# A change to a kernel

A Trainium2 kernel in Tile. Each change is traced through the code before it is run; then its result is given, and at the end why.

## The inputs

From the reference program:

~~~python
kernel_name = 'mk_flamingo_gated_d2_seqx_r4_2cfd16'
~~~

The reference program's inputs, by name, type and shape:

~~~text
x: float32 [4, 512, 512]
ctx_1024: float32 [4, 512, 256]
g_xattn: float32 [2]
g_ffn: float32 [2]
L0_xattn_Wq: float32 [128, 256]
L0_xattn_bq: float32 [128]
L0_xattn_Wk: float32 [128, 256]
L0_xattn_bk: float32 [128]
L0_ffn_Wg: float32 [8, 512, 512]
L0_ffn_Wu: float32 [8, 512, 512]
L0_ffn_Wd: float32 [8, 512, 512]
L0_ffn_Ga: float32 [2, 512, 64]
L0_ffn_Gb: float32 [2, 64, 512]
L0_ffn_Ua: float32 [2, 512, 64]
L0_ffn_Ub: float32 [2, 64, 512]
L0_ffn_Da: float32 [2, 512, 64]
L0_ffn_Db: float32 [2, 64, 512]
L0_ffn_Wr: float32 [512, 8]
L0_ffn_temperature: float32 [1]
L1_xattn_Wq: float32 [512, 512]
L1_xattn_bq: float32 [512]
L1_xattn_Wk: float32 [256, 512]
L1_xattn_bk: float32 [512]
L1_xattn_Wv: float32 [256, 512]
L1_xattn_bv: float32 [512]
L1_xattn_Wkv_dca: float32 [256, 1024]
L1_xattn_bkv_dca: float32 [1024]
L1_xattn_qn_w: float32 [32]
L1_xattn_qn_b: float32 [32]
L1_xattn_kn_w: float32 [32]
L1_xattn_kn_b: float32 [32]
L1_xattn_kn_dca_w: float32 [32]
L1_xattn_kn_dca_b: float32 [32]
L1_xattn_Wo: float32 [512, 512]
L1_xattn_bo: float32 [512]
L1_ffn_rms_weight: float32 [512]
L1_ffn_router_w: float32 [512, 8]
L1_ffn_w_gate: float32 [8, 512, 256]
L1_ffn_w_up: float32 [8, 512, 256]
L1_ffn_w_down: float32 [8, 256, 512]
L1_ffn_sw_gate: float32 [512, 256]
L1_ffn_sw_up: float32 [512, 256]
L1_ffn_sw_down: float32 [256, 512]
~~~

## The kernel

This version passes the check below. Parts that the changes do not touch are left out, as marked.

~~~python
import math
from contextlib import ExitStack
import concourse.bass as bass
import concourse.tile as tile
from concourse import mybir
from concourse.masks import make_identity
from concourse._compat import with_exitstack
FP = mybir.dt.float32
BF = mybir.dt.bfloat16
I32 = mybir.dt.int32
AF = mybir.ActivationFunctionType
ALU = mybir.AluOpType
AX = mybir.AxisListType
PSUM = bass.MemoryType.PSUM
P = 128
B, S, D = 4, 512, 512
NT = B * S // P
NC = D // P
TB = S // P
# ... lines 20 to 22 left out
ZONE_LOW = math.log(GOLDEN_LOWER / (1.0 - GOLDEN_LOWER))
ZONE_HIGH = 2.0**-23
CD = 256
H, HD, DCA = 16, 32, 16
S2 = S - DCA
E1, F1 = 8, 256
SLOTS0 = 5
SLOTS = (2 * B * S + E1 * (P - 1)) // P
# ... lines 31 to 39 stand in the diff
    tc: tile.TileContext,
    x: bass.AP,
    ctx_t: bass.AP,
    dca_t: bass.AP,
    cols: bass.AP,
    rows: bass.AP,
    wq0_t: bass.AP,
    wk0_t: bass.AP,
# ... lines 48 to 69 left out
):
    nc = tc.nc
    const = ctx.enter_context(tc.tile_pool(name="const", bufs=1))
    small = ctx.enter_context(tc.tile_pool(name="small", bufs=4))
    xlnp = tc.alloc_tile_pool(name="xlnp", bufs=2)
    xp = tc.alloc_tile_pool(name="x0", bufs=1)
    x_sb = xp.tile([P, NT, D], FP, tag="x", name="x0_sb")
    phase = []
    def open_psum(name, banks):
        phase[:] = [tc.alloc_tile_pool(name=name, bufs=1, space=PSUM), banks]
    def close_psum():
        phase[0].release()
    def bank(name):
        return phase[0].tile([P, 512], FP, tag="bank", bufs=phase[1], name=name)
    def two_banks(name):
        return phase[0].tile([P, 2, 512], FP, tag="two", bufs=2, name=name)
    open_psum("psum0", 4)
    evacuated = [0]
    def evacuate(dst, src):
        evacuated[0] += 1
        if evacuated[0] % 2:
            nc.scalar.copy(dst, src)
        else:
            nc.vector.tensor_copy(dst, src)
    def load_rows(dst, src):
        nc.sync.dma_start(out=dst, in_=src.rearrange("(c p) f -> p c f", p=P))
    def load_ctx(pool, b):
        t = pool.tile([P, CD // P, S], FP, tag="ctx", name=f"ctx_{b}")
        load_rows(t, ctx_t[b])
        return t
    xT = const.tile([P, NC, B * S], FP, tag="xT", name="xT")
    ident = const.tile([P, P], FP, tag="ident", name="ident")
    make_identity(nc, ident)
    cols_sb = const.tile([P, N_COLS], FP, tag="cols", name="cols_sb")
    gt = const.tile([P, 5], FP, tag="gt", name="gt")
    tg = const.tile([P, 4], FP, tag="tg", name="tg")
# ... lines 106 to 109 left out
    before = const.tile([P, P], BF, tag="before", name="before")
# ... lines 111 to 138 left out
    nc.gpsimd.affine_select(
        before, before, pattern=[[1, P]], compare_op=ALU.is_gt, fill=0.0, base=0, channel_multiplier=-1
    )
    nc.gpsimd.iota(
        lanes, pattern=[[1, P]], base=0, channel_multiplier=0, allow_small_or_imprecise_dtypes=True
    )
    for k, (first, step) in enumerate(((0, 1), (B * S, 1), (-B * S, -1))):
        nc.gpsimd.iota(
            lane[:, k : k + 1],
            pattern=[[0, 1]],
            base=first,
            channel_multiplier=step,
            allow_small_or_imprecise_dtypes=True,
        )
    def rsqrt(src, shape, scale, eps):
        a = small.tile(shape, FP, tag="rs_a", name="rs_a")
        r = small.tile(shape, FP, tag="rs_r", name="rs_r")
        t = small.tile(shape, FP, tag="rs_t", name="rs_t")
        nc.vector.tensor_scalar(a, src, scale, eps, ALU.mult, ALU.add)
        nc.scalar.activation(t, a, AF.Sqrt)
        nc.vector.reciprocal(r, t)
        nc.vector.tensor_tensor(t, r, r, ALU.mult)
        nc.vector.tensor_tensor(t, t, a, ALU.mult)
        nc.vector.tensor_scalar(t, t, -0.5, 1.5, ALU.mult, ALU.add)
        nc.vector.tensor_tensor(r, r, t, ALU.mult)
        return r
    def normed_transposed(b, rms, table=None):
        st = small.tile([P, TB, 6], FP, tag="ln_st", name="ln_st")
        mv = small.tile([P, TB, 2], FP, tag="ln_mv", name="ln_mv")
        for t in range(TB):
            nc.vector.bn_stats(st[:, t, :], x_sb[:, b * TB + t, :])
            nc.vector.bn_aggr(mv[:, t, :], st[:, t, :])
        r = rsqrt(mv[:, :, 1], [P, TB], 1.0, 1e-5)
        if rms:
            ms = small.tile([P, TB], FP, tag="ln_ms", name="ln_ms")
            nc.vector.tensor_tensor(ms, r, r, ALU.mult)
            nc.vector.tensor_tensor(ms, ms, mv[:, :, 1], ALU.mult)
            q = rsqrt(ms, [P, TB], 1.0, 1e-6)
            r2 = small.tile([P, TB], FP, tag="ln_r2", name="ln_r2")
            nc.vector.tensor_tensor(r2, r, q, ALU.mult)
            r = r2
        for t in range(TB):
            i = b * TB + t
            xln = xlnp.tile([P, D], FP, tag="xln", name=f"xln_{i}")
            nc.vector.tensor_scalar(
                xln, x_sb[:, i, :], mv[:, t, 0:1], r[:, t : t + 1], ALU.subtract, ALU.mult
            )
            if table is not None:
                nc.sync.dma_start(out=table[i * P : (i + 1) * P, :D], in_=xln)
            tp = bank(f"xlnT_{i}").rearrange("p (c q) -> p c q", c=NC)
            for c in range(NC):
                nc.tensor.transpose(tp[:, c, :], xln[:, c * P : (c + 1) * P], ident)
            dst = xT[:, :, i * P : (i + 1) * P]
            if rms:
                w = cols_sb[:, C_RMS : C_RMS + NC].unsqueeze(2).to_broadcast([P, NC, P])
                nc.vector.tensor_tensor(dst, tp, w, ALU.mult)
            else:
                evacuate(dst, tp)
    def over_experts(v):
        return v.unsqueeze(2).to_broadcast([P, NT, E0])
    def top_two(pool, v):
        picked = []
        for k in range(2):
            m = pool.tile([P, NT], FP, tag=f"top_m{k}", name=f"top_m{k}")
            nc.vector.tensor_reduce(m, v, AX.X, ALU.max)
            sc = pool.tile([P, NT, E0], FP, tag="top_sc", name="top_sc")
# ... lines 205 to 226 left out
    def places(pool, sel):
# ... lines 228 to 232 left out
        pp = bank("places")[:, :n]
        for w, v, first in ((before, sel, True), (all_ones, run, False)):
            nc.tensor.matmul(
                pp, lhsT=w, rhs=v.rearrange("p i e -> p (i e)"), start=first, stop=not first
# ... lines 237 to 273 left out
    def slot_tiles(sp, tiles, table, total, width, rms):
# ... lines 275 to 284 left out
        def turn(j):
            t = tiles[j]
            tp = bank(f"gotT_{t.name}").rearrange("p (c q) -> p c q", c=NC)
# ... lines 288 to 315 left out
        def turn_mid(j):
            t = tiles[j]
            tp = bank(f"midT_{t.name}")[:, :width].rearrange("p (c q) -> p c q", c=nf)
# ... lines 319 to 322 left out
        def down(j):
            t = tiles[j]
            py = bank(f"y_{t.name}")
            for f in range(nf):
                nc.tensor.matmul(
                    py, lhsT=t.mid_t[:, f, :], rhs=t.down(f), start=(f == 0), stop=(f == nf - 1)
# ... lines 329 to 355 left out
    def load_expert0(e):
        tiles = []
# ... lines 358 to 363 left out
    with tc.tile_pool(name="att0", bufs=2) as wk:
# ... lines 365 to 368 left out
        for b in range(B):
            ctx_sb = ctxs.pop(b)
# ... lines 371 to 373 left out
            for name, w, col in (("q", wq0_sb, C_BQ0), ("k", wk0_sb, C_BK0)):
                pp = bank(f"{name}0p_{b}")
                for c in range(CD // P):
                    nc.tensor.matmul(
                        pp,
                        lhsT=w[:, c, :],
                        rhs=ctx_sb[:, c, :],
                        start=(c == 0),
                        stop=(c == CD // P - 1),
                    )
                t = wk.tile([P, S], FP, tag=name, name=f"{name}0_{b}")
                nc.vector.tensor_scalar(t, pp, cols_sb[:, col : col + 1], None, ALU.add)
                qk.append(t)
            q_t, k_t = qk
            a_t = wk.tile([P, TB, S], FP, tag="a_t", name=f"a_t_{b}")
            for m in range(TB):
                pe = bank(f"e0_{b}_{m}")
                nc.tensor.matmul(
                    pe, lhsT=q_t[:, m * P : (m + 1) * P], rhs=k_t, start=True, stop=True
                )
                nm = small.tile([P, 1], FP, tag="a_nm", name="a_nm")
                nc.vector.tensor_reduce(nm, pe, AX.X, ALU.max, negate=True)
                att = wk.tile([P, S], FP, tag="att", bufs=3, name=f"att_{b}_{m}")
                sm = small.tile([P, 1], FP, tag="a_sm", name="a_sm")
                nc.scalar.activation(att, pe, AF.Exp, bias=nm, accum_out=sm)
                rs = small.tile([P, 1], FP, tag="a_rs", name="a_rs")
                nc.vector.reciprocal(rs, sm)
                nc.vector.tensor_scalar(att, att, rs, None, ALU.mult)
                tp = bank(f"attT_{b}_{m}").rearrange("p (c q) -> p c q", c=TB)
                for c in range(TB):
                    nc.tensor.transpose(tp[:, c, :], att[:, c * P : (c + 1) * P], ident)
                evacuate(a_t[:, :, m * P : (m + 1) * P], tp)
            normed_transposed(b, False)
            for t in range(TB):
                i = b * TB + t
                po = bank(f"xm_{i}")
                for c in range(NC):
                    nc.tensor.matmul(
                        po,
                        lhsT=xT[:, c, i * P : (i + 1) * P],
# ... lines 414 to 417 left out
                nc.vector.scalar_tensor_tensor(
                    x_sb[:, i, :], po, tg[:, 0:1], x_sb[:, i, :], ALU.mult, ALU.add
                )
                nc.sync.dma_start(out=sum0[i * P : (i + 1) * P, :], in_=x_sb[:, i, :])
    att0.close()
    for b in range(B):
        normed_transposed(b, False, table0)
    xp.release()
    att1 = ExitStack()
    wp1 = att1.enter_context(tc.tile_pool(name="wp1", bufs=1))
# ... lines 428 to 437 stand in the diff
        row0 = wk.tile([P, NT, E0], FP, tag="row0", name="row0")
        col0 = wk.tile([P, NT, E0], FP, tag="col0", name="col0")
        idx0 = wk.tile([P, E0, NT], I32, tag="idx0", name="idx0")
        most = wk.tile([P, 1], I32, tag="most", name="most")
        with tc.tile_pool(name="route0", bufs=1) as rp:
            def wide(name):
                return rp.tile([P, NT, E0], FP, tag=name, name=name)
            def thin(name):
                return rp.tile([P, NT], FP, tag=name, name=name)
            def shares(w, name):
                s, rs = thin(f"{name}_s"), thin(f"{name}_r")
                nc.vector.tensor_reduce(s, w, AX.X, ALU.add)
                nc.vector.tensor_scalar(rs, s, 1e-8, None, ALU.max)
                nc.vector.reciprocal(rs, rs)
                nc.vector.tensor_tensor(w, w, over_experts(rs), ALU.mult)
            z = wide("z")
            nc.vector.tensor_scalar(z, router_logits(wr0_sb, "lg0"), rtemp, None, ALU.mult)
            dist = wide("dist")
            nc.scalar.activation(dist, z, AF.Sigmoid)
            nc.vector.tensor_scalar(dist, dist, -GOLDEN_CENTER, None, ALU.add)
            zone, high = wide("zone"), wide("high")
            nc.vector.tensor_scalar(high, dist, -1.0, None, ALU.mult)
            nc.vector.tensor_tensor(dist, dist, high, ALU.max)
            nc.vector.tensor_scalar(zone, z, ZONE_LOW, None, ALU.is_ge)
            nc.vector.tensor_scalar(high, z, ZONE_HIGH, None, ALU.is_le)
            nc.vector.tensor_tensor(zone, zone, high, ALU.mult)
            fb = wide("fb")
            nc.scalar.activation(w0, dist, AF.Exp, scale=-1.0 / 0.1)
            nc.scalar.activation(fb, dist, AF.Exp, scale=-1.0 / 0.3)
            nc.vector.tensor_tensor(w0, w0, zone, ALU.mult)
            none, some = thin("none"), thin("some")
            nc.vector.tensor_reduce(none, w0, AX.X, ALU.add)
# ... lines 470 to 472 left out
            oh1, _, oh2, _ = top_two(rp, dist)
# ... lines 474 to 483 left out
            nc.vector.tensor_scalar(w0, w0, tg[:, 2:3], None, ALU.mult)
            nc.scalar.dma_start(
                out=table0[: B * S, D:].rearrange("(i p) e -> p i e", p=P), in_=w0
# ... lines 487 to 511 left out
        def weights0(pool, e, tiles):
            if e < NL0:
                for w, a_t, bb, name in zip(
                    tiles, (ga_t, ua_t, da_t), (gb, ub, db), ("g", "u", "d")
                ):
                    la = pool.tile([R0, 512], FP, tag="la", bufs=2, name=f"la_{name}_{e}")
                    lb = pool.tile([R0, 512], FP, tag="lb", bufs=2, name=f"lb_{name}_{e}")
                    nc.sync.dma_start(out=la, in_=a_t[e])
                    nc.sync.dma_start(out=lb, in_=bb[e])
                    for c in range(4):
                        pl = bank(f"lora_{name}_{e}_{c}")
# ... lines 523 to 526 left out
            return tiles
        def slots0(pool, e, first, n, name, before_first):
            ready = []
            def weights(a):
                if a == 0:
                    ready.append(before_first())
                wg, wu, wd = ready[0]
                return lambda c: (wg[:, c, :], wu[:, c, :]), lambda f: wd[:, f, :]
            return [
                Slots(
                    f"{name}_{e}_{a}",
                    idx0[:, e, first + a : first + a + 1],
# ... lines 539 to 543 left out
        ahead = {}
        def enter(e):
            mine = ahead.pop(e)
            if e + 1 < E0:
                ahead[e + 1] = weights0(wk, e + 1, load_expert0(e + 1))
# ... lines 549 to 552 left out
        ahead[0] = weights0(wk, 0, first_expert0)
        index0(wk, 1, 0, SLOTS0)
        slot_tiles(
            wk,
            [t for e in range(E0) for t in slots0(wk, e, 0, SLOTS0, "s0", lambda e=e: enter(e))],
            table0,
            sum0,
            F0,
            False,
        )
# ... lines 563 to 576 stand in the diff
            h = width // HD
            s = small.tile([P, NC * H], FP, tag="hn_s", bufs=2, name="hn_s")
            t = t.rearrange("p (h d) -> p h d", d=HD)
            nc.vector.tensor_reduce(s[:n, :h], t, AX.X, ALU.add)
            nc.vector.tensor_scalar(s[:n, :h], s[:n, :h], -1.0 / HD, None, ALU.mult)
            nc.vector.tensor_tensor(
                t, t, s[:n, :h].unsqueeze(2).to_broadcast([n, h, HD]), ALU.add
            )
        def squares(pool, raw, n, var):
            sq = pool.tile([P, D], FP, tag="sq", name="sq")
            nc.scalar.activation(sq[:n], raw, AF.Square)
            nc.vector.tensor_reduce(var, heads(sq[:n]), AX.X, ALU.add)
        def head_scaled(raw, n, r):
            nc.gpsimd.tensor_tensor(
                heads(raw), heads(raw), r.unsqueeze(2).to_broadcast([n, H, HD]), ALU.mult
            )
        def transposed(raw, n, name):
            tp = bank(name).rearrange("p (g q) -> p g q", g=NC)
            for g in range(NC):
                nc.tensor.transpose(tp[:, g, :n], raw[:, g * P : (g + 1) * P], ident[:n, :n])
            return tp
        centred(wq1_sb.rearrange("p c d -> p (c d)"), P, NC * D)
        centred(wk1_sb.rearrange("p c d -> p (c d)"), P, CD // P * D)
        centred(bq_sb, P, D)
        centred(bk_sb, P, D)
        with tc.tile_pool(name="dca", bufs=1) as dp:
            nd = B * DCA
            wd_sb = dp.tile([P, CD // P, 2 * D], FP, tag="wdca", name="wdca_sb")
            yd_sb = dp.tile([P, CD // P, nd], FP, tag="yd", name="yd_sb")
            bd_sb = dp.tile([nd, 2 * D], FP, tag="bd", name="bd_sb")
            load_rows(wd_sb, wkv1)
            load_rows(yd_sb, dca_t)
            nc.sync.dma_start(out=bd_sb, in_=rows[R_DCA : R_DCA + 2 * D].partition_broadcast(nd))
            kd = dp.tile([nd, D], FP, tag="kd", name="kd")
            vd = dp.tile([nd, D], FP, tag="vd", name="vd")
            pd = two_banks("pd")
            for z in range(2):
                for c in range(CD // P):
                    nc.tensor.matmul(
                        pd[:nd, z, :],
                        lhsT=yd_sb[:, c, :],
                        rhs=wd_sb[:, c, z * D : (z + 1) * D],
                        start=(c == 0),
                        stop=(c == CD // P - 1),
                    )
            nc.vector.tensor_tensor(kd, pd[:nd, 0, :], bd_sb[:, 0:D], ALU.add)
            nc.vector.tensor_tensor(vd, pd[:nd, 1, :], bd_sb[:, D : 2 * D], ALU.add)
            centred(kd, nd, D)
            var = dp.tile([nd, H], FP, tag="var", name="var")
            squares(dp, kd, nd, var)
# ... lines 627 to 661 stand in the diff
                index0(wk, e, SLOTS0, NT - SLOTS0)
                slot_tiles(
                    wk,
                    slots0(wk, e, SLOTS0, NT - SLOTS0, "x0", lambda w=w: w),
                    table0,
                    sum0,
                    F0,
                    False,
                )
    ffn0.close()
    xp = ctx.enter_context(tc.tile_pool(name="x1", bufs=1, side="right"))
    x_sb = xp.tile([P, NT, D], FP, tag="x", name="x1_sb")
    for b in range(B):
        nc.sync.dma_start(
            out=x_sb[:, b * TB : (b + 1) * TB, :],
# ... lines 677 to 800 stand in the diff
                nc.vector.tensor_tensor(ed, sd, over_keys(md), ALU.subtract)
                nc.scalar.activation(ed, ed, AF.Exp)
# ... lines 803 to 881 stand in the diff
    for b in range(B):
        normed_transposed(b, True, table1)
    xlnp.release()
    with tc.tile_pool(name="exp1", bufs=1, side="right") as wk:
        wgu = wk.tile([P, E1, NC * 2 * F1], FP, tag="wgu", name="wgu")
        wd = wk.tile([P, E1, F1 // P * D], FP, tag="wd", name="wd")
        idx = wk.tile([P, SLOTS], I32, tag="idx", name="idx")
        owner = wk.tile([P, SLOTS], I32, tag="owner", name="owner")
# ... lines 890 to 892 left out
        for name, src in (("swg", sg1), ("swu", su1), ("swd", sd1)):
            t = shp.tile([P, *((2, 512) if name == "swd" else (4, 256))], FP, tag=name, name=name)
            load_rows(t, src)
            shared.append(t)
# ... lines 897 to 899 left out
        with tc.tile_pool(name="route1", bufs=1) as rp:
# ... lines 901 to 911 left out
            nc.vector.tensor_tensor(p2, m2, m1, ALU.subtract)
            nc.scalar.activation(p2, p2, AF.Exp)
            nc.vector.tensor_scalar(p1, p2, 1.0, None, ALU.add)
            nc.vector.reciprocal(p1, p1)
# ... lines 916 to 919 left out
            nc.vector.tensor_scalar(w1, w1, tg[:, 3:4], None, ALU.mult)
            nc.scalar.dma_start(
                out=table1[: B * S, D:].rearrange("(i p) e -> p i e", p=P), in_=w1
            )
            cnt = rp.tile([P, E1], FP, tag="cnt", name="cnt")
            tiles = rp.tile([P, E1], I32, tag="tiles", name="tiles")
            ends = rp.tile([P, E1], FP, tag="ends", name="ends")
            base = rp.tile([P, E1], FP, tag="base", name="base")
            nc.vector.tensor_scalar(cnt, place[:, NT, :], float(P - 1), None, ALU.add)
            nc.vector.tensor_copy(tiles, cnt)
            nc.vector.tensor_scalar(tiles, tiles, 7, None, ALU.arith_shift_right)
# ... lines 931 to 938 left out
            at = rp.tile([P, NT, E1], FP, tag="at", name="at")
# ... lines 940 to 942 left out
            slot = rp.tile([P, 2, NT], FP, tag="slot", name="slot")
# ... lines 944 to 993 left out
        def shared_down(b, mid):
            for t in range(TB):
                i = b * TB + t
                po = bank(f"po_{i}")
                for f in range(F1 // P):
                    nc.tensor.matmul(
                        po,
# ... lines 1001 to 1005 left out
                nc.vector.scalar_tensor_tensor(
                    x_sb[:, i, :], po, tg[:, 3:4], x_sb[:, i, :], ALU.mult, ALU.add
                )
                nc.sync.dma_start(out=out[i * P : (i + 1) * P, :], in_=x_sb[:, i, :])
        mids = []
        for b in range(B):
            mids.append(shared_up(b))
            if b > 0:
                shared_down(b - 1, mids[b - 1])
        shared_down(B - 1, mids[-1])
        shp.release()
        def slots1(pool, j):
# ... lines 1018 to 1025 left out
            def scale(w):
                t = pool.tile([P, E1 + 1], FP, tag="wt", bufs=4, name=f"wt_{j}")
                nc.vector.tensor_tensor(t[:, :E1], w, owners[:, j, :], ALU.mult)
                nc.vector.tensor_reduce(t[:, E1:], t[:, :E1], AX.X, ALU.add)
                return t[:, E1:]
            return Slots(f"s1_{j}", idx[:, j : j + 1], weights, scale)
        with tc.tile_pool(name="slots1", bufs=1) as sp:
            slot_tiles(sp, [slots1(sp, j) for j in range(SLOTS)], table1, out, F1, True)
    close_psum()
def kernel(**inputs):
    import numpy as np
    import concourse.bacc as bacc
    from concourse.bass_utils import run_bass_kernel_spmd
    f = {k: np.asarray(v) for k, v in inputs.items()}
    a0, m0, a1, m1 = "L0_xattn_", "L0_ffn_", "L1_xattn_", "L1_ffn_"
    def swapped(v):
        return np.ascontiguousarray(np.swapaxes(v, -1, -2))
    ctx_t = swapped(f["ctx_1024"])
    cols = [f[a0 + "bq"], f[a0 + "bk"]]
    cols += [
        np.tile(f[a1 + n], P // HD)
# ... lines 1047 to 1055 stand in the diff
        "x": f["x"],
        "ctx_t": ctx_t,
        "dca_t": np.ascontiguousarray(
            ctx_t[:, :, S2:].transpose(1, 0, 2).reshape(CD, B * DCA)
        ),
        "cols": np.ascontiguousarray(np.stack(cols, axis=1)),
        "rows": np.concatenate(rows),
        "wq0_t": swapped(f[a0 + "Wq"]),
# ... lines 1064 to 1074 left out
        "wq1": f[a1 + "Wq"],
        "wk1": wkv[:, :, 0].reshape(CD, D),
        "wv1": wkv[:, :, 1].reshape(CD, D),
        "wkv1": f[a1 + "Wkv_dca"],
        "wo1": f[a1 + "Wo"],
        "wr1": f[m1 + "router_w"],
        "wgu1": np.stack(
            [f[m1 + n].reshape(E1, NC, P, F1) for n in ("w_gate", "w_up")], axis=3
        ).transpose(0, 2, 1, 3, 4).reshape(E1, P, NC * 2 * F1),
        "wd1": f[m1 + "w_down"].reshape(E1, F1 // P, P, D).transpose(0, 2, 1, 3).reshape(E1, P, F1 // P * D),
# ... lines 1085 to 1090 left out
    for name, a in arrays.items():
        a = np.ascontiguousarray(a)
        in_map[f"in_{name}"] = a
        args.append(
            nc.dram_tensor(f"in_{name}", a.shape, mybir.dt.from_np(a.dtype), kind="ExternalInput").ap()
        )
    args.append(nc.dram_tensor("out", (ROWS, D), FP, kind="ExternalOutput").ap())
# ... lines 1098 to 1100 left out
    return r.results[0]["out"][: B * S].reshape(B, S, D)
~~~

## The check

Each version is built for the chip and then run in the instruction-level simulator with its race detector on. The run must end, and the outputs must be finite and agree with the reference within bounds. A version can fail by a data race, a semaphore race, a deadlock, NaN or inf, wrong values, a read of memory that it has not written, or a refusal by the build. The simulator fills memory that was never written with NaN and refuses most reads of bytes that still belong to an earlier tile. Tile gives a tile its slot at its first write; tiles of one tag take their slots in the order in which the code first writes them, while other ready work may be reordered; a deadlock over slots is found when the kernel is built. The race detector takes semaphore waits and drains, with what follows from them, as order. Queue order serves between TensorE's matmuls and transposes, except in the row-tile case below; on another engine it does not order a compute instruction's write after an earlier compute instruction's read, whatever the distance. It also counts as data races, when nothing orders them, two engines on one PSUM bank and 32-partition quadrant, reads included; two matmuls from different row tiles of one tiling mode into one bank and quadrant; and two Pool instructions in which different Q7 cores both read or both write the same 16 partitions, the cores being counted from each operand's start partition. A wait on an engine's compute instruction covers its earlier compute instructions. Most reads of SBUF or PSUM bytes last written under another tensor's name are refused, padding included.

## Change 1, to the kernel above

~~~diff
--- before.py
+++ after.py
@@ -31,9 +31,10 @@
 ROWS = B * S + P
 WIDE = D + E1
 C_BQ0, C_BK0, C_QW, C_QB, C_KW, C_KB, C_DW, C_DB, C_RMS = range(9)
-N_COLS = C_RMS + NC
-R_BQ, R_BK, R_BV, R_BO, R_DCA, R_G = 0, D, 2 * D, 3 * D, 4 * D, 6 * D
-N_ROWS = 6 * D + 5
+C_BV = C_RMS + NC
+N_COLS = C_BV + NC
+R_BQ, R_BK, R_BO, R_DCA, R_G = 0, D, 2 * D, 3 * D, 5 * D
+N_ROWS = 5 * D + 5
 @with_exitstack
 def kernel_body(
     ctx: ExitStack,
@@ -428,10 +429,10 @@
     wq1_sb = wp1.tile([P, NC, D], FP, tag="wq1", name="wq1_sb")
     wk1_sb = wp1.tile([P, CD // P, D], FP, tag="wk1", name="wk1_sb")
     wv1_sb = wp1.tile([P, CD // P, D], FP, tag="wv1", name="wv1_sb")
-    rows_sb = wp1.tile([P, 4 * D], FP, tag="rows", name="rows_sb")
-    kd_bd = wp1.tile([P, B, NC, 4 * DCA + 4], FP, tag="kd_bd", name="kd_bd")
-    vd_bd = wp1.tile([P, B, NC, 4 * DCA], FP, tag="vd_bd", name="vd_bd")
-    qcols = wp1.tile([P, 2], FP, tag="qcols", name="qcols")
+    rows_sb = wp1.tile([P, 3 * D], FP, tag="rows", name="rows_sb")
+    kd_bd = wp1.tile([P, B, NC, 4 * DCA], FP, tag="kd_bd", name="kd_bd")
+    vd_bd = wp1.tile([P, B, D], FP, tag="vd_bd", name="vd_bd")
+    qcols = wp1.tile([P, 4], FP, tag="qcols", name="qcols")
     ones = wp1.tile([P, HD], FP, tag="ones", name="ones")
     with tc.tile_pool(name="exp0", bufs=1) as wk:
         w0 = wk.tile([P, NT, E0], FP, tag="w0", name="w0")
@@ -563,14 +564,18 @@
         load_rows(wq1_sb, wq1)
         load_rows(wk1_sb, wk1)
         load_rows(wv1_sb, wv1)
-        nc.sync.dma_start(out=rows_sb, in_=rows[0 : 4 * D].partition_broadcast(P))
+        nc.sync.dma_start(out=rows_sb, in_=rows[0 : 3 * D].partition_broadcast(P))
         bq_sb = rows_sb[:, R_BQ : R_BQ + D]
         bk_sb = rows_sb[:, R_BK : R_BK + D]
-        bv_sb = rows_sb[:, R_BV : R_BV + D]
         bo_sb = rows_sb[:, R_BO : R_BO + D]
         nc.gpsimd.memset(ones, 1.0)
         nc.vector.tensor_scalar(bo_sb, bo_sb, tg[:, 1:2], None, ALU.mult)
-        nc.vector.tensor_scalar(qcols, cols_sb[:, C_QW : C_QB + 1], HD**-0.5, None, ALU.mult)
+        nc.vector.tensor_scalar(
+            qcols[:, 2:4], cols_sb[:, C_QW : C_QB + 1], HD**-0.5, None, ALU.mult
+        )
+        nc.vector.tensor_scalar(
+            qcols[:, 0:2], qcols[:, 2:4], cols_sb[:, C_KW : C_KW + 1], None, ALU.mult
+        )
         def heads(t):
             return t.rearrange("p (h d) -> p h d", d=HD)
         def centred(t, n, width):
@@ -627,35 +632,45 @@
             r = rsqrt(var, [nd, H], 1.0 / HD, 1e-6)
             head_scaled(kd, nd, r)
             nc.gpsimd.memset(kd_bd, 0.0)
-            nc.gpsimd.memset(vd_bd, 0.0)
-            bw = dp.tile([P, 1], FP, tag="bw", name="bw")
-            nc.vector.tensor_tensor(
-                bw, cols_sb[:, C_KB : C_KB + 1], cols_sb[:, C_KW : C_KW + 1], ALU.subtract
-            )
-            nc.vector.tensor_scalar(bw, bw, 1.0 / HD, None, ALU.mult)
-            for name, raw, dst in (("kdT", kd, kd_bd), ("vdT", vd, vd_bd)):
-                tp = transposed(raw, nd, name)[:, :, :nd].rearrange("p g (b k) -> p b g k", k=DCA)
-                for j in range(4):
-                    rs = slice(j * HD, (j + 1) * HD)
-                    for b in range(B):
-                        to = dst[rs, b, :, j * DCA : (j + 1) * DCA]
-                        if dst is kd_bd:
-                            nc.vector.tensor_scalar(
-                                to,
-                                tp[rs, b],
-                                cols_sb[rs, C_DW : C_DW + 1],
-                                cols_sb[rs, C_DB : C_DB + 1],
-                                ALU.mult,
-                                ALU.add,
-                            )
-                        else:
-                            nc.vector.tensor_copy(to, tp[rs, b])
+            tp = transposed(kd, nd, "kdT")[:, :, :nd].rearrange("p g (b k) -> p b g k", k=DCA)
             for j in range(4):
                 rs = slice(j * HD, (j + 1) * HD)
                 for b in range(B):
-                    nc.vector.tensor_copy(
-                        kd_bd[rs, b, :, 4 * DCA + j], bw[rs].to_broadcast([HD, NC])
+                    nc.vector.tensor_scalar(
+                        kd_bd[rs, b, :, j * DCA : (j + 1) * DCA],
+                        tp[rs, b],
+                        cols_sb[rs, C_DW : C_DW + 1],
+                        cols_sb[rs, C_DB : C_DB + 1],
+                        ALU.mult,
+                        ALU.add,
                     )
+            pick = dp.tile([nd, B, P], FP, tag="pick", name="pick")
+            nc.gpsimd.memset(pick, 1.0)
+            nc.gpsimd.affine_select(
+                pick.rearrange("p b q -> p (b q)"),
+                pick.rearrange("p b q -> p (b q)"),
+                pattern=[[-DCA, B], [0, P // DCA], [-1, DCA]],
+                compare_op=ALU.is_equal,
+                fill=0.0,
+                base=0,
+                channel_multiplier=1,
+            )
+            own_head = dp.tile([P, D], FP, tag="own_head", name="own_head")
+            nc.gpsimd.memset(own_head, 1.0)
+            for sign, first in ((1, 0), (-1, DCA - 1)):
+                nc.gpsimd.affine_select(
+                    own_head,
+                    own_head,
+                    pattern=[[0, NC // 2], [-64 * sign, 2], [-DCA * sign, 4], [0, HD]],
+                    compare_op=ALU.is_ge,
+                    fill=0.0,
+                    base=first,
+                    channel_multiplier=sign,
+                )
+            for b in range(B):
+                pp = bank(f"vd_{b}")
+                nc.tensor.matmul(pp, lhsT=pick[:, b, :], rhs=vd, start=True, stop=True)
+                nc.vector.tensor_tensor(vd_bd[:, b, :], pp, own_head, ALU.mult)
         with tc.If(nc.values_load(most[0:1, 0:1], min_val=0, max_val=B * S) > SLOTS0 * P):
             for e in range(E0):
                 w = weights0(wk, e, load_expert0(e))
@@ -677,124 +692,111 @@
             in_=sum0[b * S : (b + 1) * S, :].rearrange("(t p) d -> p t d", p=P),
         )
     close_psum()
-    open_psum("psum1", 2)
+    open_psum("psum1", 3)
     with tc.tile_pool(name="att1", bufs=1) as wk:
         wo1_sb = wk.tile([P, NC, D], FP, tag="wo1", name="wo1_sb")
         load_rows(wo1_sb, wo1)
-        def four_scores(name, keys_out, n, lhs, rhs):
-            tiles = [two_banks(f"{name}_{p}") for p in range(2)]
-            for j in range(4):
-                rs = slice(j * HD, (j + 1) * HD)
-                nc.tensor.matmul(
-                    tiles[j // 2][:keys_out, j % 2, :n],
-                    lhsT=lhs(rs),
-                    rhs=rhs(rs),
-                    start=True,
-                    stop=True,
-                )
-            return tiles
+        class Batch:
+            pass
+        batches = []
         for b in range(B):
-            ctx_sb = load_ctx(wk, b)
-            normed_transposed(b, False)
-            q_t = xT[:, :, b * S : (b + 1) * S]
-            k_t = wk.tile([P, NC, S], FP, tag="k_t", name=f"k_t_{b}")
-            k1_t = wk.tile([P, NC, S], FP, tag="k1_t", bufs=2, name=f"k1_t_{b}")
-            v = wk.tile([P, TB, D], FP, tag="v", bufs=2, name=f"v_{b}")
-            pd_t = wk.tile([P, 2, S], FP, tag="pd_t", bufs=2, name=f"pd_t_{b}")
-            vw = wk.tile([P, 2, D], FP, tag="vw", name=f"vw_{b}")
-            var = small.tile([P, TB, H], FP, tag="hn_v", name=f"kvar_{b}")
+            t = Batch()
+            t.q_t = xT[:, :, b * S : (b + 1) * S]
+            t.nm = {}
+            batches.append(t)
+        batches[0].ctx = load_ctx(wk, 0)
+        def projections(b):
+            it = batches[b]
+            ctx_sb = it.ctx
+            it.k1_t = wk.tile([P, NC, S], FP, tag="k1_t", bufs=2, name=f"k1_t_{b}")
+            it.v = wk.tile([P, TB, D], FP, tag="v", bufs=2, name=f"v_{b}")
+            var = small.tile([P, TB * H + TB], FP, tag="hn_v", bufs=2, name=f"var_{b}")
+            hv = var[:, : TB * H].rearrange("p (t h) -> p t h", h=H)
+            tv = var[:, TB * H :]
+            st = small.tile([P, TB, 6], FP, tag="ln_st", name="ln_st")
+            mv = small.tile([P, TB, 2], FP, tag="ln_mv", name="ln_mv")
+            for t in range(TB):
+                nc.vector.bn_stats(st[:, t, :], x_sb[:, b * TB + t, :])
+                nc.vector.bn_aggr(mv[:, t, :], st[:, t, :])
+            nc.vector.tensor_scalar(tv, mv[:, :, 1], float(HD), HD * (1e-5 - 1e-6), ALU.mult, ALU.add)
+            def product(name, w, n, lhs):
+                pp = bank(name)
+                for c in range(n):
+                    nc.tensor.matmul(
+                        pp, lhsT=lhs(c), rhs=w[:, c, :], start=(c == 0), stop=(c == n - 1)
+                    )
+                return pp
             raws = []
             for t in range(TB):
-                pk, pv = bank(f"k_{b}_{t}"), bank(f"v_{b}_{t}")
-                for pp, w in ((pk, wk1_sb), (pv, wv1_sb)):
-                    for c in range(CD // P):
-                        nc.tensor.matmul(
-                            pp,
-                            lhsT=ctx_sb[:, c, t * P : (t + 1) * P],
-                            rhs=w[:, c, :],
-                            start=(c == 0),
-                            stop=(c == CD // P - 1),
-                        )
+                ts = slice(t * P, (t + 1) * P)
+                pk = product(f"k_{b}_{t}", wk1_sb, CD // P, lambda c: ctx_sb[:, c, ts])
                 raw = wk.tile([P, D], FP, tag="raw", bufs=4, name=f"kraw_{b}_{t}")
                 nc.vector.tensor_tensor(raw, pk, bk_sb, ALU.add)
-                nc.vector.tensor_tensor(v[:, t, :], pv, bv_sb, ALU.add)
-                squares(wk, raw, P, var[:, t, :])
+                squares(wk, raw, P, hv[:, t, :])
                 raws.append(raw)
-            r = rsqrt(var, [P, TB, H], 1.0 / HD, 1e-6)
-            for t, raw in enumerate(raws):
-                head_scaled(raw, P, r[:, t, :])
-                tp = transposed(raw, P, f"kT_{b}_{t}")
+                if t % 2:
+                    yield
+            r = rsqrt(var, [P, TB * H + TB], 1.0 / HD, 1e-6)
+            rh = r[:, : TB * H].rearrange("p (t h) -> p t h", h=H)
+            rt = r[:, TB * H :]
+            for t in range(TB):
                 ts = slice(t * P, (t + 1) * P)
+                head_scaled(raws[t], P, rh[:, t, :])
+                pv = product(f"v_{b}_{t}", wv1_sb, CD // P, lambda c: ctx_sb[:, c, ts])
+                nc.scalar.copy(it.v[:, t, :], pv)
+                if t % 2:
+                    yield
+            if b + 1 < B:
+                batches[b + 1].ctx = load_ctx(wk, b + 1)
+            for t in range(TB):
+                tp = transposed(raws[t], P, f"kT_{b}_{t}")
+                nc.scalar.activation(
+                    it.k1_t[:, :, t * P : (t + 1) * P], tp, AF.Copy, bias=1.0
+                )
+                if t % 2:
+                    yield
+            for t in range(TB):
+                i = b * TB + t
+                xln = xlnp.tile([P, D], FP, tag="xln", name=f"xln_{i}")
                 nc.vector.tensor_scalar(
-                    k_t[:, :, ts],
-                    tp,
-                    cols_sb[:, C_KW : C_KW + 1],
-                    cols_sb[:, C_KB : C_KB + 1],
-                    ALU.mult,
-                    ALU.add,
-                )
-                nc.scalar.activation(k1_t[:, :, ts], tp, AF.Copy, bias=1.0)
-            var = small.tile([P, TB, H], FP, tag="hn_v", name=f"qvar_{b}")
+                    xln, x_sb[:, i, :], mv[:, t, 0:1], rt[:, t : t + 1], ALU.subtract, ALU.mult
+                )
+                tp = transposed(xln, P, f"xlnT_{i}")
+                nc.scalar.copy(it.q_t[:, :, t * P : (t + 1) * P], tp)
+                if t % 2:
+                    yield
+            var = small.tile([P, TB, H], FP, tag="hn_v", bufs=2, name=f"qvar_{b}")
             raws = []
             for t in range(TB):
-                i = b * TB + t
-                pq = bank(f"q_{i}")
-                for c in range(NC):
-                    nc.tensor.matmul(
-                        pq,
-                        lhsT=xT[:, c, i * P : (i + 1) * P],
-                        rhs=wq1_sb[:, c, :],
-                        start=(c == 0),
-                        stop=(c == NC - 1),
-                    )
+                ts = slice(t * P, (t + 1) * P)
+                pq = product(f"q_{b}_{t}", wq1_sb, NC, lambda c: it.q_t[:, c, ts])
                 raw = wk.tile([P, D], FP, tag="raw", bufs=4, name=f"qraw_{b}_{t}")
                 nc.vector.tensor_tensor(raw, pq, bq_sb, ALU.add)
                 squares(wk, raw, P, var[:, t, :])
                 raws.append(raw)
+                yield
             r = rsqrt(var, [P, TB, H], 1.0 / HD, 1e-6)
-            for t, raw in enumerate(raws):
-                head_scaled(raw, P, r[:, t, :])
-                tp = transposed(raw, P, f"qT_{b}_{t}")
-                nc.scalar.activation(
-                    q_t[:, :, t * P : (t + 1) * P],
-                    tp,
-                    AF.Identity,
-                    scale=qcols[:, 0:1],
-                    bias=qcols[:, 1:2],
-                )
-            for g in range(NC):
-                pw = bank(f"vw_{b}_{g}")
-                rs = slice(g % 2 * 64, g % 2 * 64 + 64)
-                nc.tensor.matmul(
-                    pw[rs], lhsT=vd_bd[:, b, g, :], rhs=wo1_sb[:, g, :], start=True, stop=True
-                )
-                evacuate(vw[rs, g // 2, :], pw[rs])
-            for t in range(TB):
-                ts = slice(t * P, (t + 1) * P)
-                nm = small.tile([P, H], FP, tag="s_nm", name=f"nm_{b}_{t}")
-                for g in range(NC):
-                    tiles = four_scores(
-                        f"m_{b}_{t}_{g}",
-                        P,
-                        S2,
-                        lambda rs, g=g, ts=ts: q_t[rs, g, ts],
-                        lambda rs, g=g: k_t[rs, g, :S2],
+            eds, qs = [], []
+            def turned(t):
+                head_scaled(raws[t], P, r[:, t, :])
+                tp = transposed(raws[t], P, f"qT_{b}_{t}")
+                q = wk.tile([P, NC, P], FP, tag="q", bufs=2, name=f"qd_{b}_{t}")
+                for dst, k in ((it.q_t[:, :, t * P : (t + 1) * P], 0), (q, 2)):
+                    nc.scalar.activation(
+                        dst, tp, AF.Identity, scale=qcols[:, k : k + 1], bias=qcols[:, k + 1 : k + 2]
                     )
-                    for p, sc in enumerate(tiles):
-                        h = g * 4 + p * 2
-                        nc.vector.tensor_reduce(
-                            nm[:, h : h + 2], sc[:, :, :S2], AX.X, ALU.max, negate=True
-                        )
-                w = 4 * DCA + 4
+                qs.append(q)
+            def last_keys(t):
+                w = 4 * DCA
                 pd = bank(f"d_{b}_{t}")[:, : NC * w].rearrange("p (g w) -> p g w", w=w)
                 for g in range(NC):
                     nc.tensor.matmul(
-                        pd[:, g, :], lhsT=q_t[:, g, ts], rhs=kd_bd[:, b, g, :], start=True, stop=True
+                        pd[:, g, :], lhsT=qs[t][:, g, :], rhs=kd_bd[:, b, g, :], start=True, stop=True
                     )
-                sd = pd[:, :, : 4 * DCA].rearrange("p g (j k) -> p g j k", k=DCA)
+                sd = pd.rearrange("p g (j k) -> p g j k", k=DCA)
                 md = small.tile([P, NC, 4], FP, tag="d_m", name="d_m")
                 rd = small.tile([P, NC, 4], FP, tag="d_r", name="d_r")
-                ed = wk.tile([P, NC, 4, DCA], FP, tag="ed", bufs=2, name=f"ed_{b}_{t}")
+                ed = wk.tile([P, NC, 4, DCA], FP, tag="ed", bufs=4, name=f"ed_{b}_{t}")
                 def over_keys(s):
                     return s.unsqueeze(3).to_broadcast([P, NC, 4, DCA])
                 nc.vector.tensor_reduce(md, sd, AX.X, ALU.max)
@@ -803,79 +805,181 @@
                 nc.vector.tensor_reduce(rd, ed, AX.X, ALU.add)
                 nc.vector.reciprocal(rd, rd)
                 nc.gpsimd.tensor_tensor(ed, ed, over_keys(rd), ALU.mult)
-                al = small.tile([P, H], FP, tag="s_al", name=f"al_{b}_{t}")
-                nc.vector.scalar_tensor_tensor(
-                    al.rearrange("p (g j) -> p g j", j=4),
-                    nm.rearrange("p (g j) -> p g j", j=4),
-                    1.0 / HD,
-                    pd[:, :, 4 * DCA :],
-                    ALU.mult,
-                    ALU.add,
-                )
-                wide = wk.tile([P, D], FP, tag="wide", name=f"wide_{b}_{t}")
-                nc.gpsimd.tensor_copy(heads(wide), al.unsqueeze(2).to_broadcast([P, H, HD]))
-                tp = transposed(wide, P, f"alT_{b}_{t}")
-                nc.vector.scalar_tensor_tensor(
-                    q_t[:, :, ts],
-                    q_t[:, :, ts],
-                    cols_sb[:, C_KW : C_KW + 1],
-                    tp,
-                    ALU.mult,
-                    ALU.add,
-                )
-                ef = ed.rearrange("p g j k -> p (g j k)")
+                eds.append(ed)
+            for t in range(0, TB, 2):
+                for what in (turned, last_keys):
+                    what(t)
+                    what(t + 1)
+                    yield
+            it.pd_t = wk.tile([P, 2, S], FP, tag="pd_t", name=f"pd_t_{b}")
+            for t in range(TB):
+                ef = eds[t].rearrange("p g j k -> p (g j k)")
                 tp = bank(f"edT_{b}_{t}")[:, : 2 * P].rearrange("p (z q) -> p z q", z=2)
                 for z in range(2):
                     nc.tensor.transpose(tp[:, z, :], ef[:, z * P : (z + 1) * P], ident)
-                evacuate(pd_t[:, :, ts], tp)
+                nc.scalar.copy(it.pd_t[:, :, t * P : (t + 1) * P], tp)
+            yield
+        def maxima(b, g, t, heads_of):
+            it = batches[b]
+            if t == 0 and heads_of[0] == 0:
+                it.nm[g] = small.tile([P, TB, 4], FP, tag="s_nm", name=f"nm_{b}_{g}")
+            for j in heads_of:
+                rs = slice(j * HD, (j + 1) * HD)
+                pm = bank(f"m_{b}_{g}_{t}_{j}")
+                nc.tensor.matmul(
+                    pm[:, :S2],
+                    lhsT=it.q_t[rs, g, t * P : (t + 1) * P],
+                    rhs=it.k1_t[rs, g, :S2],
+                    start=True,
+                    stop=True,
+                )
+                nc.vector.tensor_reduce(
+                    it.nm[g][:, t, j : j + 1], pm[:, :S2], AX.X, ALU.max, negate=True
+                )
+        def shifted(b, g):
+            it = batches[b]
+            wide = wk.tile([P, TB, 4, HD], FP, tag="wide", name=f"wide_{b}_{g}")
+            nc.gpsimd.tensor_copy(wide, it.nm[g].unsqueeze(3).to_broadcast([P, TB, 4, HD]))
+            tp = bank(f"nmT_{b}_{g}").rearrange("p (t q) -> p t q", t=TB)
+            for t in range(TB):
+                nc.tensor.transpose(tp[:, t, :], wide[:, t].rearrange("p j d -> p (j d)"), ident)
+            q = it.q_t[:, g, :]
+            nc.vector.scalar_tensor_tensor(
+                q, tp.rearrange("p t q -> p (t q)"), 1.0 / HD, q, ALU.mult, ALU.add
+            )
+        def keys_of(c):
+            return P if c < TB - 1 else P - DCA
+        def exponents(b, g, c):
+            it, n = batches[b], keys_of(c)
+            sc = phase[0].tile([P, 4, S], FP, tag="sc", name=f"sc_{b}_{g}_{c}")
+            for j in range(4):
+                rs = slice(j * HD, (j + 1) * HD)
+                nc.tensor.matmul(
+                    sc[:n, j, :],
+                    lhsT=it.k1_t[rs, g, c * P : c * P + n],
+                    rhs=it.q_t[rs, g, :],
+                    start=True,
+                    stop=True,
+                )
+            it.pt = wk.tile([P, 4, S], FP, tag="pt", bufs=2, name=f"pt_{b}_{g}_{c}")
+            nc.scalar.activation(it.pt[:n], sc[:n], AF.Exp)
+            if c == 0:
+                it.pt0 = it.pt
+            elif c == 1:
+                it.acc = wk.tile([P, 4, S], FP, tag="acc", name=f"acc_{b}_{g}")
+                nc.gpsimd.tensor_tensor(it.acc, it.pt0, it.pt, ALU.add)
+            else:
+                nc.gpsimd.tensor_tensor(it.acc[:n], it.acc[:n], it.pt[:n], ALU.add)
+            return it.pt
+        def weighted(b, g, c, pt):
+            it, n = batches[b], keys_of(c)
+            if c == 0:
+                it.po = phase[0].tile([P, S], FP, tag="o", name=f"o_{b}_{g}")
+            for j in range(4):
+                h = g * 4 + j
+                nc.tensor.matmul(
+                    it.po[j * HD : (j + 1) * HD, :],
+                    lhsT=it.v[:n, c, h * HD : (h + 1) * HD],
+                    rhs=pt[:n, j, :],
+                    start=(c == 0),
+                    stop=(c == TB - 1),
+                )
+            if c == TB - 1:
+                nc.scalar.copy(it.q_t[:, g, :], it.po)
+        def normalized(b, g):
+            it = batches[b]
+            q = it.q_t[:, g, :]
+            ps = bank(f"s_{b}_{g}")
+            for j in range(4):
+                nc.tensor.matmul(
+                    ps[j * HD : (j + 1) * HD, :], lhsT=ones, rhs=it.acc[:, j, :], start=True, stop=True
+                )
+            rs = wk.tile([P, S], FP, tag="rs", name=f"rs_{b}_{g}")
+            nc.scalar.copy(rs, ps)
+            nc.vector.reciprocal(rs, rs)
+            nc.vector.tensor_tensor(q, q, rs, ALU.mult)
+            rows_of = slice(g % 2 * 64, g % 2 * 64 + 64)
+            pv = bank(f"dv_{b}_{g}")
+            nc.tensor.matmul(
+                pv,
+                lhsT=vd_bd[rows_of, b, g * P : (g + 1) * P],
+                rhs=it.pd_t[rows_of, g // 2, :],
+                start=True,
+                stop=True,
+            )
+            nc.vector.scalar_tensor_tensor(
+                q, pv, cols_sb[:, C_BV + g : C_BV + g + 1], q, ALU.add, ALU.add
+            )
+        def output(b, t):
+            it = batches[b]
+            i = b * TB + t
+            py = bank(f"y_{i}")
             for g in range(NC):
-                po = phase[0].tile([P, S], FP, tag="o", name=f"o_{b}_{g}")
-                ps = phase[0].tile([P, S], FP, tag="sum", name=f"s_{b}_{g}")
-                for c in range(TB):
-                    n = P if c < TB - 1 else P - DCA
-                    tiles = four_scores(
-                        f"sc_{b}_{g}_{c}",
-                        n,
-                        S,
-                        lambda rs, g=g, c=c, n=n: k1_t[rs, g, c * P : c * P + n],
-                        lambda rs, g=g: q_t[rs, g, :],
-                    )
-                    pts = []
-                    for p, sc in enumerate(tiles):
-                        pt = wk.tile([P, 2, S], FP, tag="pt", bufs=4, name=f"pt_{b}_{g}_{c}_{p}")
-                        nc.scalar.activation(pt[:n], sc[:n], AF.Exp)
-                        pts.append(pt)
-                    for dst, w in ((po, None), (ps, ones)):
-                        for j in range(4):
-                            h = g * 4 + j
-                            nc.tensor.matmul(
-                                dst[j * HD : (j + 1) * HD, :],
-                                lhsT=v[:n, c, h * HD : (h + 1) * HD] if w is None else w[:n],
-                                rhs=pts[j // 2][:n, j % 2, :],
-                                start=(c == 0),
-                                stop=(c == TB - 1),
-                            )
-                rs = wk.tile([P, S], FP, tag="rs", name=f"rs_{b}_{g}")
-                nc.scalar.copy(rs, ps)
-                nc.scalar.copy(q_t[:, g, :], po)
-                nc.vector.reciprocal(rs, rs)
-                nc.gpsimd.tensor_tensor(q_t[:, g, :], q_t[:, g, :], rs, ALU.mult)
-            for t in range(TB):
-                i = b * TB + t
-                ts = slice(t * P, (t + 1) * P)
-                py = bank(f"y_{i}")
-                for g in range(NC):
-                    nc.tensor.matmul(
-                        py, lhsT=q_t[:, g, ts], rhs=wo1_sb[:, g, :], start=(g == 0), stop=False
-                    )
-                for z in range(2):
-                    nc.tensor.matmul(
-                        py, lhsT=pd_t[:, z, ts], rhs=vw[:, z, :], start=False, stop=(z == 1)
-                    )
-                nc.vector.scalar_tensor_tensor(
-                    x_sb[:, i, :], py, tg[:, 1:2], x_sb[:, i, :], ALU.mult, ALU.add
-                )
-                nc.gpsimd.tensor_tensor(x_sb[:, i, :], x_sb[:, i, :], bo_sb, ALU.add)
+                nc.tensor.matmul(
+                    py,
+                    lhsT=it.q_t[:, g, t * P : (t + 1) * P],
+                    rhs=wo1_sb[:, g, :],
+                    start=(g == 0),
+                    stop=(g == NC - 1),
+                )
+            nc.vector.scalar_tensor_tensor(
+                x_sb[:, i, :], py, tg[:, 1:2], x_sb[:, i, :], ALU.mult, ALU.add
+            )
+            nc.gpsimd.tensor_tensor(x_sb[:, i, :], x_sb[:, i, :], bo_sb, ALU.add)
+        with tc.manual_schedule(engines={mybir.EngineType.PE}):
+            per = NC * TB
+            ahead = 5
+            slots = [(b, g, c) for b in range(B) for g in range(NC) for c in range(TB)]
+            steps = {b: projections(b) for b in range(B)}
+            n_steps = 16
+            lead = ahead + n_steps
+            pending = []
+            def step(b):
+                next(steps[b], None)
+            def look_ahead(n, heads_of):
+                if n < len(slots):
+                    b, g, t = slots[n]
+                    maxima(b, g, t, heads_of)
+                    if t == TB - 1 and heads_of[-1] == 3:
+                        pending.append((n - ahead + 1, lambda: shifted(b, g)))
+            for _ in steps[0]:
+                pass
+            for n in range(ahead):
+                look_ahead(n, (0, 1))
+                look_ahead(n, (2, 3))
+                if pending:
+                    pending.pop()[1]()
+            before_that = None
+            for n in range(len(slots) + per):
+                if n < len(slots):
+                    now = slots[n]
+                    pt = exponents(*now)
+                else:
+                    now = None
+                look_ahead(n + ahead, (0, 1))
+                if before_that is not None:
+                    weighted(*before_that)
+                look_ahead(n + ahead, (2, 3))
+                due = [p for p in pending if p[0] <= n]
+                pending = [p for p in pending if p[0] > n]
+                for _, call in due:
+                    call()
+                for b in range(1, B):
+                    if per * b - lead <= n < per * b - ahead or n == per * b + 2:
+                        step(b)
+                        if n < lead - per:
+                            step(b)
+                if now is not None:
+                    b, g, c = now
+                    before_that = (b, g, c, pt)
+                    if c == TB - 1:
+                        pending.append((n + 2, lambda b=b, g=g: normalized(b, g)))
+                        if g == NC - 1:
+                            for t in range(TB):
+                                pending.append((n + 3 + t, lambda b=b, t=t: output(b, t)))
+                else:
+                    before_that = None
+            assert not pending
     att1.close()
     close_psum()
     open_psum("psum2", 4)
@@ -1047,9 +1151,10 @@
         for n in ("qn_w", "qn_b", "kn_w", "kn_b", "kn_dca_w", "kn_dca_b")
     ]
     cols += list(f[m1 + "rms_weight"].reshape(NC, P))
+    bkv = np.concatenate([f[a1 + "bk"], f[a1 + "bv"]]).reshape(H, 2, HD)
+    cols += list(bkv[:, 1].reshape(NC, P))
     wkv = np.concatenate([f[a1 + "Wk"], f[a1 + "Wv"]], axis=1).reshape(CD, H, 2, HD)
-    bkv = np.concatenate([f[a1 + "bk"], f[a1 + "bv"]]).reshape(H, 2, HD)
-    rows = [f[a1 + "bq"], bkv[:, 0].reshape(D), bkv[:, 1].reshape(D)]
+    rows = [f[a1 + "bq"], bkv[:, 0].reshape(D)]
     rows += [f[a1 + "bo"], f[a1 + "bkv_dca"]]
     rows += [f["g_xattn"], f["g_ffn"], f[m0 + "temperature"]]
     arrays = {
~~~

### Trace

1. Hunks in order.
 - Constants: `R_BV` goes; `C_BV` adds NC columns; rows shrink to 5*D+5.
 - `wp1`: `rows_sb` is 3*D wide, `kd_bd` 64 wide, `vd_bd` [P, B, D], `qcols` [P, 4].
 - Load and scaling: `rows[0 : 3 * D]`, and `qcols` in two parts.
 - `dca`: `vd_bd` is now built from `pick`, `own_head` and a matmul into `bank("vd_{b}")`.
 - att1: `open_psum("psum1", 3)`, a generator `projections`, tags k1_t, v, raw, ed, q, pd_t, pt, acc, wide, rs, PSUM tags bank, sc, o, and a PE order fixed by `tc.manual_schedule`.
 - Host: bv moves from `rows` to `cols`.

2. Host layout. `rows` holds bq, bk, bo, then bkv_dca (2*D), then five scalars. That matches 0, D, 2D, 3D, 5D. `cols` holds 2 + 6 + 4 rms + 4 bv, so `C_BV = C_RMS + NC` names the first bv column. `bkv[:, 1]` is (16, 32), reshaped to (4, 128), so column g holds heads 4g to 4g+3. `bkv` is formed before `cols +=`. These indices agree.

3. `vd_bd`. `pick` keeps 1.0 where row - 16b - k = 0, so the matmul (K = 64, M = 128) gives vd[16b + q%16, d] at partition q. `own_head` keeps q - 64(g%2) - 16j in 0..15. `pd_t` row q of half z holds g = 2z + q//64, j = (q%64)//16, k = q%16. The `normalized` operands `vd_bd[rows_of, b, g * P : (g + 1) * P]` and `pd_t[rows_of, g // 2, :]` both start at partition 0 or 64. Every row of `vd_bd` is written by `tensor_tensor(vd_bd[:, b, :], pp, own_head, ...)`, so losing the memset leaves no hole. `kd_bd` keeps its memset.

4. Mathematics of the shift. `it.q_t` is q times kw, and `k1_t` is normalised k plus 1. q·kb is constant over keys, so softmax drops it. The keys are centred per head, so adding nm/HD to q adds nm/32 × 32 = nm to each score. nm is the negated maximum of the same product `q_t`·`k1_t`. The row variance gets `HD * (1e-5 - 1e-6)`, then scale 1/HD and eps 1e-6, which is var + 1e-5. The value bias after normalisation is equal because the weights sum to 1. Values are sound.

5. PSUM. 3 banks for "bank", [P, 4, 512] FP = 8 KiB = 4 banks for "sc", 1 for "o": 8 of 8. Do row tiles meet in one bank? In `exponents`, row tile j writes `sc[:n, j, :]`, its own bank. In `maxima` each j takes a fresh `bank` tile, reduced before reuse. `weighted` and the sums use one row span and four column quadrants, and the Trainium skill's PSUM page makes quadrants independent zero regions. No conflict here. `acc` rows 112..127 are filled by the c = 1 add on all 128 partitions, so the sum with K = 128 reads written bytes.

6. Generator count. Yields: k 2, v 2, kT 2, xln 2, q 4, turned/last_keys 4, final 1, which is 17. Batch 1 steps at n = 0..10, doubled for n < 5: 10 + 6 = 16, and the 17th at n = 18. Batch 2 steps at n = 11..26, batch 3 at n = 27..42; the 17th steps fall at n = 34 and 50. `maxima` of batch 1 begins at n + 5 = 16, n = 11, after step 16 at n = 10. Counts agree.

7. Buffers across batches, PE being held to written order.
 - `pd_t`, one buffer: batch b writes at n = 16b + 2; `normalized(b-1, 3)` runs at 16b + 1. Clear.
 - `ed`, four: batch 1 reads at n = 18; batch 2 writes first at step 14, n = 24. Clear.
 - `k1_t`, two: batch 2 writes first at step 5, n = 15. Batch 0's last reader `exponents(0, 3, 3)` stands earlier in the n = 15 iteration. Clear, by one place.
 - `raw`, `q`: each reader stands before the next group's writers.
 - `ctx`: the next load follows the last v product.

8. `v`, two buffers: `it.v = wk.tile([P, TB, D], FP, tag="v", bufs=2, ...)`. Batches 0 and 1 hold both. Batch 2's first write is `nc.scalar.copy(it.v[:, t, :], pv)` in step 3, n = 13, earlier than `k1_t`. Batch 0's last reader is `weighted(0, 3, 3)`. `exponents(0, 3, 3)` is at n = 15, `before_that` is set at its end, so `weighted(*before_that)` runs at n = 16. The copies placed at n = 13 must therefore wait for PE work written three iterations later. Does that only delay ACT, or does PE also wait?

9. PE between those points, with three "bank" slots.
 - n = 13, step 3: products `v_2_0` and `v_2_1` take two slots. Each is freed only by its copy, and each copy waits for the v slot.
 - n = 14: `exponents(0, 3, 2)` uses "sc". The four `maxima` of slot 19 pass one after another through the third slot, each freed by its DVE reduce. `weighted(0, 3, 1)` uses "o". No `normalized` is due, since the one for g = 2 was due at n = 13.
 - n = 14, step 4: `v_2_2` takes the third slot and its copy also waits. `v_2_3` needs a fourth. All three are held by copies into the same unplaced `v` tile.
 - The first matmul of `v_2_3` thus waits for a copy; the copy waits for batch 0's `v` to be released; the release waits for `weighted(0, 3, 3)`, which stands behind `v_2_3` in PE order.
 The cycle closes.

10. Could order save it? `with tc.manual_schedule(engines={mybir.EngineType.PE})` encloses the loop. By its name it keeps PE in written order, so the weighted matmuls of n = 15 and 16 cannot be brought forward past `v_2_3`. "bank" tiles are also first written in code order, so no later bank can relieve it. Batch 1 does not show the fault: its `v` takes the second free buffer. `it.v` is the only destination of those copies, so not even one can finish early.

11. Remaining places. SBUF: `k_t` (8 KiB), `vw` (4 KiB) and one `pd_t` (4 KiB) go; `acc` (8 KiB), `q` (4 KiB) and two more `ed` (2 KiB) come; `vd_bd` grows 4 KiB while `rows_sb` loses 2 KiB: no growth of note. Operands: each `scalar_tensor_tensor` has one PSUM tensor input, and GpSimd touches only SBUF. `pending` empties by n = 69 of 80, so the assert holds.

12. Weighing. Values, bank rules and initialisation hold. The slot cycle of `v` against three banks at n = 13 to 16 does not depend on timing, given PE in written order, and is met while the kernel is built. The only reserve is the exact meaning of `manual_schedule`. The forecast is a deadlock over slots.

Verdict before the run: it deadlocks (chance of passing: 10 in 100).

### Result

The version deadlocked.

~~~text
DeadlockException: Deadlock detected!
Tile ctx_3_8483 (needed by I-8484, InstDMACopy from kernel.py::96) is waiting for a slot of tag 'ctx' of pool 'att1' (bufs=1); all of that tag's slots are held by ctx_2_7816.
Tile xln_10_8635 (needed by I-8636, InstTensorScalarPtr from kernel.py::761) is waiting for a slot of tag 'xln' of pool 'xlnp' (bufs=2); all of that tag's slots are held by xln_8_8571, xln_9_8579.
Tile v_2_8289 (needed by I-8410, InstTensorCopy from kernel.py::746) is waiting for a slot of tag 'v' of pool 'att1' (bufs=2); all of that tag's slots are held by v_0_7308, v_1_7691.
Tile v_2_3_8446 (needed by I-8447, InstMatmult from kernel.py::725) is waiting for a slot of tag 'bank' of pool 'psum1' (bufs=3); all of that tag's slots are held by v_2_0_8407, v_2_1_8412, v_2_2_8441.
If the tiles on a line above must be live at the same time, raise bufs= for their tag or give some of them another tag.
  line 1203, in kernel: with tile.TileContext(nc) as tc:
~~~

## Trying a fix

Steps 8 and 9 found it: `v_2_8289` waits behind `v_0_7308` and `v_1_7691`, while `v_2_0`, `v_2_1`, `v_2_2` hold the three banks that `v_2_3_8446` needs. The waits of `ctx_3` and `xln_10` follow from it. The v copies must stand after `weighted(0, 3, 3)`.

~~~diff
--- before.py
+++ after.py
@@ -743,4 +743,22 @@
                 ts = slice(t * P, (t + 1) * P)
                 head_scaled(raws[t], P, rh[:, t, :])
+                i = b * TB + t
+                xln = xlnp.tile([P, D], FP, tag="xln", name=f"xln_{i}")
+                nc.vector.tensor_scalar(
+                    xln, x_sb[:, i, :], mv[:, t, 0:1], rt[:, t : t + 1], ALU.subtract, ALU.mult
+                )
+                tp = transposed(xln, P, f"xlnT_{i}")
+                nc.scalar.copy(it.q_t[:, :, ts], tp)
+                if t % 2:
+                    yield
+            for t in range(TB):
+                tp = transposed(raws[t], P, f"kT_{b}_{t}")
+                nc.scalar.activation(
+                    it.k1_t[:, :, t * P : (t + 1) * P], tp, AF.Copy, bias=1.0
+                )
+                if t % 2:
+                    yield
+            for t in range(TB):
+                ts = slice(t * P, (t + 1) * P)
                 pv = product(f"v_{b}_{t}", wv1_sb, CD // P, lambda c: ctx_sb[:, c, ts])
                 nc.scalar.copy(it.v[:, t, :], pv)
@@ -749,21 +767,4 @@
             if b + 1 < B:
                 batches[b + 1].ctx = load_ctx(wk, b + 1)
-            for t in range(TB):
-                tp = transposed(raws[t], P, f"kT_{b}_{t}")
-                nc.scalar.activation(
-                    it.k1_t[:, :, t * P : (t + 1) * P], tp, AF.Copy, bias=1.0
-                )
-                if t % 2:
-                    yield
-            for t in range(TB):
-                i = b * TB + t
-                xln = xlnp.tile([P, D], FP, tag="xln", name=f"xln_{i}")
-                nc.vector.tensor_scalar(
-                    xln, x_sb[:, i, :], mv[:, t, 0:1], rt[:, t : t + 1], ALU.subtract, ALU.mult
-                )
-                tp = transposed(xln, P, f"xlnT_{i}")
-                nc.scalar.copy(it.q_t[:, :, t * P : (t + 1) * P], tp)
-                if t % 2:
-                    yield
             var = small.tile([P, TB, H], FP, tag="hn_v", bufs=2, name=f"qvar_{b}")
             raws = []
~~~

The v products become steps 7 and 8: n = 17 and 18 for batch 2, n = 33 and 34 for batch 3, after the last `weighted` at 16 and 32. The kT steps stay 5 and 6, so `k1_t` keeps its margin, and the step count stays 17. `ctx` loads later, yet before the k products at n = 27. No space is added. A hidden race or value fault elsewhere remains the main risk. Chance of passing: 82 in 100.

The patched version gave wrong values.

~~~text
output 0 (4, 512, 512): relative error 6.703e-01 (under 2e-2 is asked for); farthest at (1, 486, 164): 299.6640319824219 for -129.45907592773438
~~~

### A second try, on top of the first

The first fault is gone: the build ends and the outputs are compared. A second one that it hid now shows, as relative error 6.703e-01. For slot n = (b, g, 3) the change queues `normalized` for n + 2. Iteration n + 2 opens with `exponents(b, g + 1, 1)` while g < 3, and that call sets `it.acc` to the tile `acc_{b}_{g+1}`. `normalized(b, g)` runs later in the iteration and reads `rhs=it.acc[:, j, :]`, so three of four groups are divided by the next group's sum over key blocks 0 and 1. Group 3 is right, because the next slots belong to another `Batch`. The late-bound `it.acc` is the fault. A repair can hand over the tile current when c = 3 is queued. `nm[g]` is kept per group, and `v`, `q_t`, `pd_t` per batch, so these are safe.

~~~diff
--- before.py
+++ after.py
@@ -888,5 +888,5 @@
             if c == TB - 1:
                 nc.scalar.copy(it.q_t[:, g, :], it.po)
-        def normalized(b, g):
+        def normalized(b, g, acc):
             it = batches[b]
             q = it.q_t[:, g, :]
@@ -894,5 +894,5 @@
             for j in range(4):
                 nc.tensor.matmul(
-                    ps[j * HD : (j + 1) * HD, :], lhsT=ones, rhs=it.acc[:, j, :], start=True, stop=True
+                    ps[j * HD : (j + 1) * HD, :], lhsT=ones, rhs=acc[:, j, :], start=True, stop=True
                 )
             rs = wk.tile([P, S], FP, tag="rs", name=f"rs_{b}_{g}")
@@ -975,5 +975,6 @@
                     before_that = (b, g, c, pt)
                     if c == TB - 1:
-                        pending.append((n + 2, lambda b=b, g=g: normalized(b, g)))
+                        acc = batches[b].acc
+                        pending.append((n + 2, lambda b=b, g=g, acc=acc: normalized(b, g, acc)))
                         if g == NC - 1:
                             for t in range(TB):
~~~

Each group is now divided by its own sum. The new risk is that `acc` has one buffer: the add of c = 1 is traced before the old tile's sum matmuls. Those need only the old sums and a bank, while the PE work ahead of them, among it `exponents` of c = 1, `maxima` of a later slot and `weighted` of c = 0, does not need the new `acc`. The batch boundaries already ran in this order and built. What remains is a read traced after the next tile's write, or another value fault. Chance of passing: 80 in 100.

The patched version passed the check.

The run confirms both repairs together: the build ends and the values agree; the patched version was not run on a chip. The slot cycle and the wrong divisor are cured, not quieted, and the pipeline stays. The first try's sentence that the v copies must stand after `weighted(0, 3, 3)` is too strict: a third `v` buffer, if SBUF has room for it, would also break that cycle. Given up is some lead: the v products and the next `ctx` load stand four steps later, and with one `acc` buffer the c = 1 add waits for the previous group's sum matmuls.

## Why change 1 failed

First fault: a slot goes to a new tile only when the old tile's last use is done. The message names the tiles that wait and the tiles that hold the slots. With PE kept in written order by `manual_schedule`, that reader must not stand behind work which itself waits for the new tile. Before the change, each batch's attention was written out before the next batch's projections, so every last reader of an old `v` stood ahead of a third one's first write.

Second fault: Python evaluates `it.acc` when the deferred call runs, not when it is queued. The call then names whichever tile the attribute holds, and Tile orders that read correctly without any error, so only the comparison of values finds it. Before the change nothing was deferred: the sum accumulated in `ps`, a tile local to the group's own loop body.

On a chip. The build stops while the instructions are being ordered, so no program exists and nothing reaches a chip.

The trace in hindsight. The forecast of a deadlock was right. Steps 8 and 9 decided it. Step 10's reserve about `manual_schedule`, a guess from its name, is settled.

Step 4's "Values are sound" is false, and so is step 12's "Values, bank rules and initialisation hold" as far as the values go. The trace never followed `it.acc` into the deferred `normalized`. The earliest case is n = 5, for g = 0 of batch 0. The first try's run ended in wrong values, and the patched version, which captures `acc` when the call is queued, passed.

To carry over. When a generator's steps are interleaved into a fixed PE order, find for each rotating tag the iteration of the old tile's last use and of the new tile's first write, and count the slots of other tags, here PSUM banks, that are held in between. Check too that deferred calls do not read an attribute reassigned before they run.
